# A change to a kernel

A Trainium2 kernel in raw Bass. Each change is traced through the code before it is run; then its result is given, and at the end why.

## The inputs

From the reference program:

~~~python
kernel_name = 'mk_conv_preact_d1_conv_nchw384_r2_6287c4'
_drawn_inputs = setup_inputs
def setup_inputs(seed: int=0):
    np.random.seed(seed)
    _w = jnp.asarray
    def _rec_inputs():
        import jax
        import jax.numpy as jnp
        _gk = jax.random.key(seed)
        x = -0.0001538 + 1 * jax.random.normal(jax.random.fold_in(_gk, 1), (16, 192, 32, 32), jnp.float32)
        return x
    x = _rec_inputs()
    def _L0_conv_setup():
        import jax, jax.numpy as jnp
        import numpy as np
        DIM = 192
        DIM_HEAD = 32
        NUM_HEAD = DIM // DIM_HEAD
        SCALE = DIM_HEAD ** (-0.5)
        key = jax.random.key(seed)
        k1, k2, k3, k4 = jax.random.split(key, 4)
        x = jax.random.normal(k1, (16, DIM, 32, 32), dtype=jnp.float32)
        qkv_w = jax.random.normal(k2, (3 * DIM, DIM), dtype=jnp.float32) * DIM ** (-0.5)
        proj_w = jax.random.normal(k3, (DIM, DIM), dtype=jnp.float32) * DIM ** (-0.5)
        proj_b = jax.random.normal(k4, (DIM,), dtype=jnp.float32) * 0.01
        return {'x': x, 'qkv_w': qkv_w, 'proj_w': proj_w, 'proj_b': proj_b}
    _L0_conv_all = _L0_conv_setup()
    _L0_conv_in = {k: v for k, v in _L0_conv_all.items() if k in ('qkv_w', 'proj_w', 'proj_b')}
    del _L0_conv_all
    return {'x': x, 'L0_conv_qkv_w': _L0_conv_in['qkv_w'], 'L0_conv_proj_w': _L0_conv_in['proj_w'], 'L0_conv_proj_b': _L0_conv_in['proj_b']}
def setup_inputs(seed=0):
    import zlib
    import numpy as np
    out = dict(_drawn_inputs(seed))
    spreads = {}
    factors = {'L0_conv_proj_b': 6.007}
    for name, (base, spread) in spreads.items():
        noise = np.random.default_rng([zlib.crc32(name.encode()), seed]).standard_normal(out[name].shape)
        drawn = base * np.exp(spread * noise) if base else spread * noise
        out[name] = jnp.asarray(drawn.astype(out[name].dtype))
    for name, factor in factors.items():
        out[name] = (out[name] * factor).astype(out[name].dtype)
    return out
~~~

## The kernel

This version passes the check below.

~~~python
from contextlib import ExitStack
from math import sqrt
import numpy as np
import concourse.bass as bass
from concourse import mybir
F32 = mybir.dt.float32
F16 = mybir.dt.float16
ALU = mybir.AluOpType
ACT = mybir.ActivationFunctionType
AX_X = mybir.AxisListType.X
BATCH = 16
C = 192
H = W = 32
N = H * W
HEADS = 6
D = C // HEADS
GROUPS = 32
GROUP = C // GROUPS
EPS = 1e-5
SCALE = D ** -0.5
P = 128
HALF = 512
HALVES = N // HALF
TILES = N // P
PAIRS = HEADS // 2
SLOTS = PAIRS * TILES
CB = C - P
SCORE_UNITS = 4
SCORE_BANKS = 2
MAX_BANKS = 3
MAX_UNITS = SCORE_UNITS * SLOTS // MAX_BANKS
RING = 4
PAIR_RING = 4
OM = C // 2
STACK = 3 * D
SHIFTED = STACK + 2
SHIFT = 2.0 ** 15
LIMIT = 8192.0
XHAT_MAX = sqrt(GROUP * N)
PROJ_LIMIT = 64.0
LEAD = 12
SHIFT_SLOTS = {5: 1, 13: 2, 21: 0}
STATS_AT = ((16, 1), (16, 3), (17, 1), (17, 3))
AGGREGATE_AT = (20, 2)
MEAN_SLOT, VAR_SLOT = 0, 2
XHAT_AT = ((3, 3), (4, 1), (5, 3), (6, 1), (6, 3), (7, 3), (9, 1), (9, 3))
XLO_SLOTS = (8, 10)
QK_FIRST_SLOTS = (12, 13, 14, 15, 16, 17)
QK_SECOND_SLOTS = (17, 19, 22)
V_SECOND_SLOTS = (14, 15, 18, 20)
V_SLOTS = (7, 8, 11, 14)
QK_SLOTS = (12, 16, 19)
QK_LATE_SLOTS = (3, 4, 6)
PROJ_SLOTS = (17, 18, 20, 22)
EXTRA_SLOTS = (*SHIFT_SLOTS, MEAN_SLOT, VAR_SLOT, *V_SLOTS, *QK_SLOTS, *QK_LATE_SLOTS, *PROJ_SLOTS)
assert len(set(EXTRA_SLOTS)) == len(EXTRA_SLOTS)
STACK_SLOTS = {7: 0, 9: 1, 11: 2}
LOAD_SLOT = 10
PAIR = 2
PAIR_COUNTED = PAIR + 3
PAIRS_A_HEAD = TILES // PAIR
HEADS_TAKEN = TILES
SUMS_TAKEN = TILES + 4
SUMS_SPREAD = TILES + 5
INVERTED = TILES + 6
INV_SPREAD = TILES + 7
DIVIDED = TILES + 11
MOVED = (23, 22, 22)
COUNT_UNIT, HEADS_UNIT, SUMS_UNIT = 3, 2, 3
STATS = 9
XHAT = 8
LO = 2
MOVE = 16
ATTN_MOVES = 4
STACK_MOVES = 6
class Step:
    def __init__(self, b, at, extras):
        self.b = b
        self.parity = at % 2
        self.attend = 0 <= at < BATCH
        self.follow = 0 <= at + 1 < BATCH
        self.project_in = 0 <= at + 2 < BATCH
        self.take_stats = 0 <= at + 3 < BATCH
        self.tail = 0 <= at - 1 < BATCH
        self.qk_slots = {-2: QK_FIRST_SLOTS, -1: QK_SECOND_SLOTS}.get(at, QK_SLOTS)
        self.v_slots = V_SECOND_SLOTS if at == -1 else V_SLOTS
        self.late = at >= 0 and self.follow
        self.extras = extras
    def extra(self, s):
        if s in SHIFT_SLOTS and (self.follow if SHIFT_SLOTS[s] == 0 else self.attend):
            return "shift", SHIFT_SLOTS[s]
        if self.project_in and s in (MEAN_SLOT, VAR_SLOT):
            return ("mean", 0) if s == MEAN_SLOT else ("var", 0)
        if self.follow and s in self.v_slots:
            return "v", self.v_slots.index(s)
        if self.project_in and s in self.qk_slots:
            return "qk", self.qk_slots.index(s)
        if self.late and s in QK_LATE_SLOTS:
            return "qk", len(QK_SLOTS) + QK_LATE_SLOTS.index(s)
        if self.tail and s in PROJ_SLOTS:
            return "proj", PROJ_SLOTS.index(s)
        return None
    def maxed(self, s):
        if s < SLOTS - LEAD:
            return (self.b, self.parity, s + LEAD) if self.attend else None
        return (self.b + 1, 1 - self.parity, s + LEAD - SLOTS) if self.follow else None
    def shifted(self, pair):
        return (self.b + 1, 1 - self.parity) if pair == 0 else (self.b, self.parity)
    def made(self, i):
        return (self.b + 2, self.parity) if i < len(self.qk_slots) else (self.b + 1, 1 - self.parity)
    def ordinal(self, slot):
        return self.extras + sum(self.extra(s) is not None for s in range(slot))
    def due(self, s, offset, every):
        at = s - offset
        if at % every == 0 and at >= 0 and self.attend:
            return [(self.b, self.parity, at // every)]
        if at % every == 0 and -SLOTS <= at < 0 and self.tail:
            return [(self.b - 1, 1 - self.parity, (at + SLOTS) // every)]
        return []
    def moved(self, s):
        return [x for p in range(PAIRS) for x in self.due(s, MOVED[p], TILES) if x[2] == p]
SPREAD = 4 * HALF // P
SETUP = 19
LOOP_FIRST, LOOP_END = 1, 13
def run_steps(eng, step):
    extras = 0
    for at in range(-3, LOOP_FIRST):
        st = Step(at, at, extras)
        step(st)
        extras = st.ordinal(SLOTS)
    per = Step(LOOP_FIRST, LOOP_FIRST, 0).ordinal(SLOTS)
    with eng.Fori(0, (LOOP_END - LOOP_FIRST) // 2) as i:
        for k in range(2):
            step(Step(2 * i + (LOOP_FIRST + k), LOOP_FIRST + k, 2 * per * i + (extras + per * k)))
    extras += per * (LOOP_END - LOOP_FIRST)
    for at in range(LOOP_END, BATCH + 1):
        st = Step(at, at, extras)
        step(st)
        extras = st.ordinal(SLOTS)
def due(count):
    return not isinstance(count, int) or count > 0
def group_norm_attention(nc, x, qkv_wT, proj_wT, proj_b, group_mean, identity, out):
    with ExitStack() as ctx:
        def sb(name, shape, dt):
            return ctx.enter_context(nc.sbuf_tensor(name, shape, dt))
        def psum(name, shape):
            return ctx.enter_context(nc.psum_tensor(name, shape, F32))
        def sem(name):
            return ctx.enter_context(nc.semaphore(name))
        scores_ps = psum("scores_ps", [P, SCORE_BANKS, HALF])
        max_ps = psum("max_ps", [P, MAX_BANKS, HALF])
        extra_ps = psum("extra_ps", [P, HALF])
        heads_ps = psum("heads_ps", [P, HALF])
        sums_ps = psum("sums_ps", [P, HALF])
        q_stack = sb("q_stack", [P, 2, HEADS, N], F16)
        k_stack = sb("k_stack", [P, 2, HEADS, N], F16)
        v_sb = sb("v_sb", [P, 2, TILES, C], F32)
        probs = sb("probs", [P, 2, RING, N], F32)
        prob_pairs = sb("prob_pairs", [P, 2, PAIR_RING, N], F32)
        xhat_a_hi = sb("xhat_a_hi", [P, 2, N], F16)
        xhat_a_lo = sb("xhat_a_lo", [P, 2, N], F16)
        xhat_b = sb("xhat_b", [P, 2, N], F16)
        xhat = sb("xhat", [P, 2, N], F32)
        x_sb = sb("x_sb", [P, 2, N], F32)
        qk_hi = sb("qk_hi", [P, 3, N], F16)
        qk_lo = sb("qk_lo", [P, 3, N], F16)
        heads_sb = sb("heads_sb", [P, 2, HALF], F32)
        sums_sb = sb("sums_sb", [P, HALF], F32)
        sums_spread = sb("sums_spread", [P, SPREAD], F32)
        inv_spread = sb("inv_spread", [P, SPREAD], F32)
        inv_rows = nc.dram_tensor("inv_rows", (4, HALF), F32, kind="Internal").ap()
        inv_sb = sb("inv_sb", [P, HALF], F32)
        heads_out = sb("heads_out", [P, HALF], F32)
        heads_hi = sb("heads_hi", [P, HALF], F16)
        heads_lo = sb("heads_lo", [P, HALF], F16)
        attn_a_hi = sb("attn_a_hi", [P, N], F16)
        attn_a_lo = sb("attn_a_lo", [P, N], F16)
        attn_b = sb("attn_b", [P, N], F16)
        x_res = sb("x_res", [OM, 2, N], F32)
        projected = sb("projected", [OM, 2, HALF], F32)
        w_f32 = prob_pairs[:, 0, 0:2, 0:3 * C]
        wp_f32 = prob_pairs[:, 0, 2:4, 0:C]
        w_abs = prob_pairs[:, 1, 0:2, 0:3 * C]
        wp_abs = prob_pairs[:, 1, 2:4, 0:C]
        w_hi = sb("w_hi", [P, 2, 3 * C], F16)
        w_lo = sb("w_lo", [P, 2, 3 * C], F16)
        wp_hi = sb("wp_hi", [P, 2, C], F16)
        wp_lo = sb("wp_lo", [P, 2, C], F16)
        bias = sb("bias", [OM, 2], F32)
        mean_a = sb("mean_a", [P, 2, P], F32)
        mean_b = sb("mean_b", [CB, 2, P], F32)
        ident = sb("ident", [P, P], F32)
        ones = sb("ones", [P, P], F32)
        l1_max = sb("l1_max", [P, 4], F32)
        unscale = sb("unscale", [P, 4], F32)
        rescale = sb("rescale", [P, 4], F32)
        proj_unscale = sb("proj_unscale", [P, 1], F32)
        exp_scale = sb("exp_scale", [P, 1], F32)
        half_stats = sb("half_stats", [P, 2, HALVES, 6], F32)
        chan_stats = sb("chan_stats", [P, 2, 2], F32)
        neg_mu = sb("neg_mu", [P, 2], F32)
        mu_off = sb("mu_off", [P, 2], F32)
        mu_off2 = sb("mu_off2", [P, 2], F32)
        chan_var = sb("chan_var", [P, 2], F32)
        var_eps = sb("var_eps", [P, 2], F32)
        minus_half = sb("minus_half", [P, 2], F32)
        rstd = sb("rstd", [P, 2], F32)
        neg_mu_rstd = sb("neg_mu_rstd", [P, 2], F32)
        half_max = sb("half_max", [P, 2, TILES, HALVES], F32)
        neg_max = sb("neg_max", [P, 2 * TILES], F32)
        shift_rows = sb("shift_rows", [2 * TILES, 2, P], F16)
        const_loaded = sem("const_loaded")
        setup = sem("setup")
        l1_ready = sem("l1_ready")
        shift_set = sem("shift_set")
        x_loaded = sem("x_loaded")
        stats_step = sem("stats_step")
        halves_seen = sem("halves_seen")
        rstd_step = sem("rstd_step")
        xhat_ready = sem("xhat_ready")
        xlo_ready = sem("xlo_ready")
        max_filled = [sem(f"max_filled{i}") for i in range(MAX_BANKS)]
        max_read = [sem(f"max_read{i}") for i in range(MAX_BANKS)]
        extra_filled = sem("extra_filled")
        extra_freed = sem("extra_freed")
        qk_hi_ready = sem("qk_hi_ready")
        stacked = [sem(f"stacked{p}") for p in range(PAIRS)]
        neg_max_ready = sem("neg_max_ready")
        shift_step = sem("shift_step")
        shift_moved = sem("shift_moved")
        scores_ready = sem("scores_ready")
        probs_ready = sem("probs_ready")
        pairs_added = sem("pairs_added")
        heads_done = sem("heads_done")
        sums_done = sem("sums_done")
        heads_taken = sem("heads_taken")
        sums_taken = sem("sums_taken")
        sums_spread_out = sem("sums_spread_out")
        inverted = sem("inverted")
        inv_gathered = sem("inv_gathered")
        inv_broadcast = sem("inv_broadcast")
        divided = sem("divided")
        heads_hi_ready = sem("heads_hi_ready")
        heads_lo_ready = sem("heads_lo_ready")
        proj_taken = sem("proj_taken")
        residual_added = sem("residual_added")
        attn_moved = sem("attn_moved")
        res_loaded = sem("res_loaded")
        y_stored = sem("y_stored")
        block = ctx.enter_context(nc.Block())
        @block.sync
        def _(sp):
            sp.dma_start(w_f32[:, 0, :], qkv_wT[0:P, :]).then_inc(const_loaded, MOVE)
            for r in range(2):
                sp.dma_start(w_f32[CB * r:CB * (r + 1), 1, :], qkv_wT[P:C, :]).then_inc(const_loaded, MOVE)
            sp.dma_start(wp_f32[:, 0, :], proj_wT[0:P, :]).then_inc(const_loaded, MOVE)
            for r in range(2):
                sp.dma_start(wp_f32[CB * r:CB * (r + 1), 1, :], proj_wT[P:C, :]).then_inc(const_loaded, MOVE)
            sp.dma_start(bias[:, :], proj_b).then_inc(const_loaded, MOVE)
            sp.dma_start(ident[:, :], identity).then_inc(const_loaded, MOVE)
            sp.dma_start(mean_a[:, 0, :], group_mean[0:P, 0:P]).then_inc(const_loaded, MOVE)
            sp.dma_start(mean_b[:, 0, :], group_mean[P:C, 0:P]).then_inc(const_loaded, MOVE)
            for r in range(2):
                to = slice(CB * r, CB * (r + 1))
                sp.dma_start(mean_a[:, 1, to], group_mean[0:P, P:C]).then_inc(const_loaded, MOVE)
                sp.dma_start(mean_b[:, 1, to], group_mean[P:C, P:C]).then_inc(const_loaded, MOVE)
            def load_x(j):
                sp.dma_start(x_sb[:, 0, :], x[j, 0:P, :]).then_inc(x_loaded, MOVE)
                for r in range(2):
                    sp.dma_start(x_sb[CB * r:CB * (r + 1), 1, :], x[j, P:C, :]).then_inc(x_loaded, MOVE)
            load_x(0)
            sp.sem_inc(y_stored, MOVE)
            def stack_pair(par, p):
                for stack, row, parts in ((q_stack, 2 * D * p, (qk_hi, qk_lo, qk_hi)),
                                          (k_stack, C + 2 * D * p, (qk_hi, qk_hi, qk_lo))):
                    for n, part in enumerate(parts):
                        sp.dma_start(stack[D * n:D * (n + 1), par, 2 * p:2 * p + 2, :],
                                     part[row % P:row % P + 2 * D, row // P, :]).then_inc(stacked[p], MOVE)
            def step(st):
                b = st.b
                for s in range(SLOTS):
                    if s == QK_FIRST_SLOTS[-1] + 1 and not st.follow and st.project_in:
                        sp.wait_ge(extra_freed, st.ordinal(s))
                        for p in range(PAIRS):
                            stack_pair(st.parity, p)
                    if s in STACK_SLOTS and st.late:
                        sp.wait_ge(extra_freed, st.ordinal(QK_LATE_SLOTS[-1]) + 1)
                        stack_pair(1 - st.parity, STACK_SLOTS[s])
                    if s > 0 and st.extra(s - 1) is not None and st.extra(s - 1)[0] == "shift":
                        p = st.extra(s - 1)[1]
                        j, par = st.shifted(p)
                        sp.wait_ge(shift_step, 2 * (PAIRS * j + p + 1))
                        for part in range(2):
                            sp.dma_start(q_stack[STACK + part:STACK + part + 1, par, 2 * p:2 * p + 2, :],
                                         shift_rows[:, part, :]).then_inc(shift_moved, MOVE)
                    for j, par, p in st.due(s, SUMS_SPREAD, TILES):
                        k = PAIRS * j + p
                        sp.wait_ge(sums_taken, k + 1)
                        sp.dma_start(sums_spread[:, :], sums_sb[0:P:D, :]
                                     ).then_inc(sums_spread_out, MOVE)
                    for j, par, p in st.due(s, INV_SPREAD, TILES):
                        k = PAIRS * j + p
                        sp.wait_ge(inverted, k + 1)
                        sp.dma_start(inv_rows[:, :].rearrange("g (q n) -> (g q) n", n=SPREAD),
                                     inv_spread[:, :]).then_inc(inv_gathered, MOVE)
                        sp.wait_ge(inv_gathered, MOVE * (k + 1))
                        sp.dma_start(inv_sb[:, :], inv_rows[:, :].unsqueeze(1).broadcast_to([4, D, HALF])
                                     ).then_inc(inv_broadcast, MOVE)
                    for j, par, p in st.moved(s):
                        if p == 0 and st.tail:
                            sp.wait_ge(residual_added, 4 * b)
                        else:
                            sp.wait_ge(heads_lo_ready, PAIRS * j + p + 1)
                        for half in range(HALVES):
                            n, rows = slice(HALF * half, HALF * (half + 1)), slice(2 * D * half, 2 * D * (half + 1))
                            for lo, (to, row) in enumerate((((attn_a_hi, 0), (attn_a_lo, 0)),
                                                            ((attn_a_hi, 2 * D), (attn_a_lo, 2 * D)),
                                                            ((attn_b, 0), (attn_b, 2 * D)))[p]):
                                sp.dma_start(to[row:row + 2 * D, n],
                                             (heads_hi, heads_lo)[lo][rows, :]).then_inc(attn_moved, MOVE)
                    if s == 4 and st.tail:
                        sp.wait_ge(y_stored, MOVE * b)
                        sp.dma_start(x_res[:, :, :],
                                     x[b - 1, :, :].rearrange("(t p) n -> p t n", p=OM)).then_inc(res_loaded, MOVE)
                    if s == LOAD_SLOT and st.project_in and not (isinstance(b, int) and b + 3 >= BATCH):
                        sp.wait_ge(xhat_ready, XHAT * (b + 3))
                        load_x(b + 3)
                    if s == SLOTS - 1 and st.tail:
                        sp.wait_ge(residual_added, 4 * b)
                        sp.dma_start(out[b - 1, :, :].rearrange("(t p) n -> p t n", p=OM),
                                     x_res[:, :, :]).then_inc(y_stored, MOVE)
            run_steps(sp, step)
            sp.wait_ge(y_stored, MOVE * (BATCH + 1))
        @block.tensor
        def _(pe):
            pe.wait_ge(setup, 5)
            for i in range(4):
                ps = extra_ps[:, 0:C] if i == 3 else (scores_ps[:, i, 0:C] if i < 2 else max_ps[:, 0, 0:C])
                w = (wp_abs[:, :, :] if i == 3 else w_abs[:, :, C * i:C * (i + 1)])
                pe.matmul(ps, ones[:, :], w[:, 0, :], start=True, stop=False)
                last = pe.matmul(ps, ones[0:CB, :], w[0:CB, 1, :], start=False, stop=True)
            last.then_inc(l1_ready, 1)
            def row_max(st, s, u):
                j, par, s = st.maxed(s)
                p, tile = divmod(s, TILES)
                a, half = divmod(u, 2)
                h = 2 * p + a
                turn, bank = divmod(SCORE_UNITS * s + u, MAX_BANKS)
                g = MAX_UNITS * j + turn
                if tile == 0 and u == 0:
                    pe.wait_ge(stacked[p], MOVE * STACK_MOVES * (j + 1))
                if due(g):
                    pe.wait_ge(max_read[bank], g)
                pe.matmul(max_ps[:, bank, :], q_stack[0:STACK, par, h, P * tile:P * (tile + 1)],
                          k_stack[0:STACK, par, h, HALF * half:HALF * (half + 1)],
                          start=True, stop=True).then_inc(max_filled[bank], 1)
            def fill(st, s, part):
                kind, i = st.extra(s)
                g = st.ordinal(s)
                if part == 0 and due(g):
                    pe.wait_ge(extra_freed, g)
                last = None
                if kind == "shift" and part == 0:
                    pe.wait_ge(neg_max_ready, PAIRS * st.shifted(i)[0] + i + 1)
                    last = pe.transpose(extra_ps[0:2 * TILES, 0:P], neg_max[:, :], ident[:, :])
                elif kind in ("mean", "var") and part == 0:
                    pe.wait_ge(stats_step, STATS * (st.b + 2) + (6 if kind == "mean" else 9))
                    for t in range(2):
                        per_chan = (chan_stats[:, 0, 0:1], chan_stats[0:CB, 1, 0:1]) if kind == "mean" else \
                            (chan_var[:, 0:1], chan_var[0:CB, 1:2])
                        pe.matmul(extra_ps[:, t:t + 1], mean_a[:, t, :], per_chan[0], start=True, stop=False)
                        last = pe.matmul(extra_ps[:, t:t + 1], mean_b[:, t, :], per_chan[1],
                                         start=False, stop=True)
                elif kind == "qk":
                    t, half = divmod(i, 2)
                    j, par = st.made(i)
                    if i == 0 and part == 0:
                        pe.wait_ge(xlo_ready, LO * (j + 1))
                    o, n = slice(P * t, P * (t + 1)), slice(HALF * half, HALF * (half + 1))
                    last = product(part, extra_ps[:, :], w_hi[:, :, o], w_lo[:, :, o], xhat_a_hi[:, par, n],
                                   xhat_a_lo[:, par, n], xhat_b[:, par, n])
                elif kind == "v":
                    par, o = 1 - st.parity, slice(2 * C, 3 * C)
                    n = slice(P * (2 * i + part), P * (2 * i + part + 1))
                    to = extra_ps[:, C * part:C * (part + 1)]
                    pe.matmul(to, xhat_a_hi[:, par, n], w_hi[:, 0, o], start=True, stop=False)
                    pe.matmul(to, xhat_a_hi[:, par, n], w_lo[:, 0, o], start=False, stop=False)
                    pe.matmul(to, xhat_a_lo[:, par, n], w_hi[:, 0, o], start=False, stop=False)
                    pe.matmul(to, xhat_b[:, par, n], w_hi[:, 1, o], start=False, stop=False)
                    second = pe.matmul(to, xhat_b[0:CB, par, n], w_lo[0:CB, 1, o], start=False, stop=True)
                    last = second if part == 1 else None
                elif kind == "proj":
                    t, half = divmod(i, 2)
                    if i == 0 and part == 0:
                        pe.wait_ge(attn_moved, MOVE * ATTN_MOVES * PAIRS * st.b)
                    o, n = slice(OM * t, OM * (t + 1)), slice(HALF * half, HALF * (half + 1))
                    last = product(part, extra_ps[0:OM, :], wp_hi[:, :, o], wp_lo[:, :, o], attn_a_hi[:, n],
                                   attn_a_lo[:, n], attn_b[:, n])
                if last is not None:
                    last.then_inc(extra_filled, 1)
            def product(part, to, hi, lo, a_hi, a_lo, b):
                if part == 0:
                    pe.matmul(to, hi[:, 0, :], a_hi, start=True, stop=False)
                    pe.matmul(to, lo[:, 0, :], a_hi, start=False, stop=False)
                    pe.matmul(to, hi[:, 0, :], a_lo, start=False, stop=False)
                    return None
                pe.matmul(to, hi[:, 1, :], b, start=False, stop=False)
                return pe.matmul(to, lo[0:CB, 1, :], b[0:CB, :], start=False, stop=True)
            def score(st, s, u):
                p, tile = divmod(s, TILES)
                a, half = divmod(u, 2)
                h, g = 2 * p + a, SCORE_UNITS * (SLOTS * st.b + s) + u
                if tile == 0 and u == 0:
                    pe.wait_ge(shift_moved, MOVE * 2 * (PAIRS * st.b + p + 1))
                if due(g - SCORE_BANKS + 1):
                    pe.wait_ge(probs_ready, g - SCORE_BANKS + 1)
                pe.matmul(scores_ps[:, u_bank(s, u), :],
                          k_stack[0:SHIFTED, st.parity, h, P * tile:P * (tile + 1)],
                          q_stack[0:SHIFTED, st.parity, h, HALF * half:HALF * (half + 1)],
                          start=True, stop=True).then_inc(scores_ready, 1)
            def weigh(b, par, s):
                p, tile = divmod(s, TILES)
                pe.wait_ge(probs_ready, SCORE_UNITS * (SLOTS * b + s + 1))
                if tile == 0 and due(PAIRS * b + p):
                    pe.wait_ge(heads_taken, PAIRS * b + p)
                for half in range(HALVES):
                    for a in range(2):
                        at, h = D * (2 * half + a), 2 * p + a
                        last = pe.matmul(heads_ps[at:at + D, :],
                                         v_sb[:, par, tile, D * h:D * (h + 1)],
                                         probs[:, a, s % RING, HALF * half:HALF * (half + 1)],
                                         start=(tile == 0), stop=(tile == TILES - 1))
                last.then_inc(heads_done, 1)
            def count(b, q):
                p, at_pair = divmod(q, PAIRS_A_HEAD)
                pe.wait_ge(pairs_added, 2 * (SLOTS // PAIR * b + q + 1))
                if at_pair == 0 and due(PAIRS * b + p):
                    pe.wait_ge(sums_taken, PAIRS * b + p)
                for half in range(HALVES):
                    for a in range(2):
                        at = D * (2 * half + a)
                        last = pe.matmul(sums_ps[at:at + D, :], ones[:, 0:D],
                                         prob_pairs[:, a, q % PAIR_RING, HALF * half:HALF * (half + 1)],
                                         start=(at_pair == 0), stop=(at_pair == PAIRS_A_HEAD - 1))
                last.then_inc(sums_done, 1)
            pe.wait_ge(setup, SETUP)
            pe.wait_ge(shift_set, 1)
            def step(st):
                for s in range(SLOTS):
                    for u in range(SCORE_UNITS):
                        if st.attend:
                            score(st, s, u)
                        if u == 1:
                            if s == 0 and st.tail:
                                weigh(st.b - 1, 1 - st.parity, SLOTS - 1)
                            elif s > 0 and st.attend:
                                weigh(st.b, st.parity, s - 1)
                        if u >= 2 and st.extra(s) is not None:
                            fill(st, s, u - 2)
                        if u == COUNT_UNIT:
                            for j, par, q in st.due(s, PAIR_COUNTED, PAIR):
                                count(j, q)
                        if st.maxed(s) is not None:
                            row_max(st, s, u)
            run_steps(pe, step)
        @block.scalar
        def _(act):
            def take(st, s):
                kind, i = s > 0 and st.extra(s - 1) or (None, 0)
                if kind in ("qk", "v", "proj"):
                    g = st.ordinal(s - 1)
                    act.wait_ge(extra_filled, g + 1)
                if kind == "qk":
                    t, half = divmod(i, 2)
                    if i == 0 and due(st.b + 2):
                        for p in range(PAIRS):
                            act.wait_ge(stacked[p], MOVE * STACK_MOVES * (st.b + 2))
                    nc.scalar.copy(qk_hi[:, t, HALF * half:HALF * (half + 1)],
                                   extra_ps[:, :]).then_inc(qk_hi_ready, 1)
                elif kind == "v":
                    nc.scalar.copy(v_sb[:, 1 - st.parity, 2 * i:2 * i + 2, :].rearrange("p t c -> p (t c)"),
                                   extra_ps[:, 0:2 * C]).then_inc(extra_freed, 1)
                elif kind == "proj":
                    if i >= 2:
                        act.wait_ge(residual_added, 4 * (st.b - 1) + i - 1)
                    elif i == 0:
                        act.wait_ge(res_loaded, MOVE * st.b)
                    nc.scalar.activation(projected[:, i % 2, :], extra_ps[0:OM, :], ACT.Identity,
                                         bias=bias[:, i // 2:i // 2 + 1], scale=proj_unscale[0:OM, 0:1]
                                         ).then_inc(extra_freed, 1)
            def split_heads(st, s):
                for j, par, p in st.due(s, DIVIDED + 1, TILES):
                    k = PAIRS * j + p
                    act.wait_ge(divided, k + 1)
                    if due(k):
                        act.wait_ge(attn_moved, MOVE * ATTN_MOVES * k)
                    nc.scalar.copy(heads_hi[:, :], heads_out[:, :]).then_inc(heads_hi_ready, 1)
            def normalise(st, k):
                t, hi, half = k // 4, k // 2 % 2, k % 2
                if k == 0:
                    act.wait_ge(rstd_step, 2 * (st.b + 3))
                    if due(st.b + 2):
                        act.wait_ge(xlo_ready, LO * (st.b + 2))
                n = slice(HALF * half, HALF * (half + 1))
                to = (xhat[:, t, n], (xhat_a_hi, xhat_b)[t][:, st.parity, n])[hi]
                nc.scalar.activation(to, x_sb[:, t, n], ACT.Identity, bias=neg_mu_rstd[:, t:t + 1],
                                     scale=rstd[:, t:t + 1]).then_inc(xhat_ready, 1)
            def copy_heads(st, s):
                for j, par, p in st.due(s, HEADS_TAKEN, TILES):
                    k = PAIRS * j + p
                    act.wait_ge(heads_done, TILES * (k + 1))
                    if due(k - 1):
                        act.wait_ge(divided, k - 1)
                    nc.scalar.copy(heads_sb[:, (par + p) % 2, :], heads_ps[:, :]).then_inc(heads_taken, 1)
            def copy_sums(st, s):
                for j, par, p in st.due(s, SUMS_TAKEN, TILES):
                    k = PAIRS * j + p
                    act.wait_ge(sums_done, PAIRS_A_HEAD * (k + 1))
                    if due(k):
                        act.wait_ge(sums_spread_out, MOVE * k)
                    nc.scalar.copy(sums_sb[:, :], sums_ps[:, :]).then_inc(sums_taken, 1)
            def between(st, s, u):
                if u == 1:
                    split_heads(st, s)
                if st.project_in and (s, u) in XHAT_AT:
                    normalise(st, XHAT_AT.index((s, u)))
                if u == HEADS_UNIT:
                    copy_heads(st, s)
                if u == SUMS_UNIT:
                    copy_sums(st, s)
            def step(st):
                for s in range(SLOTS):
                    take(st, s)
                    if st.attend:
                        for u in range(SCORE_UNITS):
                            a, half = divmod(u, 2)
                            g = SCORE_UNITS * (SLOTS * st.b + s) + u
                            if u == 0 and due(SLOTS * st.b + s - RING + 1):
                                act.wait_ge(heads_done, SLOTS * st.b + s - RING + 1)
                                act.wait_ge(pairs_added, 2 * (SLOTS // 2 * st.b + (s - RING) // 2 + 1))
                            act.wait_ge(scores_ready, g + 1)
                            nc.scalar.activation(probs[:, a, s % RING, HALF * half:HALF * (half + 1)],
                                                 scores_ps[:, u_bank(s, u), :], ACT.Exp,
                                                 scale=exp_scale[:, 0:1]).then_inc(probs_ready, 1)
                            between(st, s, u)
                    else:
                        for u in range(SCORE_UNITS):
                            between(st, s, u)
            run_steps(act, step)
        @block.gpsimd
        def _(pool):
            nc.gpsimd.memset(k_stack[STACK:SHIFTED, :, :, :], SHIFT).then_inc(shift_set, 1)
            def step(st):
                for s in range(SLOTS):
                    if st.project_in and s == VAR_SLOT:
                        pool.wait_ge(extra_freed, st.ordinal(s) + 1)
                        nc.gpsimd.tensor_tensor(rstd[:, :], var_eps[:, :], minus_half[:, :],
                                                ALU.pow).then_inc(rstd_step, 1)
                        pool.wait_ge(rstd_step, 2 * (st.b + 2) + 1)
                        nc.gpsimd.tensor_tensor(neg_mu_rstd[:, :], neg_mu[:, :], rstd[:, :],
                                                ALU.mult).then_inc(rstd_step, 1)
                    if st.project_in and s == XLO_SLOTS[0]:
                        pool.wait_ge(xhat_ready, XHAT * (st.b + 2) + XHAT // 2)
                        nc.gpsimd.tensor_tensor(xhat_a_lo[:, st.parity, :], xhat[:, 0, :],
                                                xhat_a_hi[:, st.parity, :], ALU.subtract).then_inc(xlo_ready, 1)
                    if st.project_in and s == XLO_SLOTS[1]:
                        pool.wait_ge(xhat_ready, XHAT * (st.b + 3))
                        if st.attend:
                            pool.wait_ge(pairs_added, 2 * (SLOTS // 2 * st.b + s // 2))
                        else:
                            pool.wait_ge(xlo_ready, 2 * (st.b + 2) + 1)
                        nc.gpsimd.tensor_tensor(xhat_b[CB:P, st.parity, :], xhat[CB:P, 1, :],
                                                xhat_b[CB:P, st.parity, :], ALU.subtract).then_inc(xlo_ready, 1)
                        pool.wait_ge(xlo_ready, 2 * (st.b + 3))
                    for j, par, p in st.due(s, DIVIDED, TILES):
                        k = PAIRS * j + p
                        pool.wait_ge(inv_broadcast, MOVE * (k + 1))
                        if due(k):
                            pool.wait_ge(heads_lo_ready, k)
                        nc.gpsimd.tensor_tensor(heads_out[:, :], heads_sb[:, (par + p) % 2, :], inv_sb[:, :],
                                                ALU.mult).then_inc(divided, 1)
                    for j, par, p in st.due(s, DIVIDED + 2, TILES):
                        k = PAIRS * j + p
                        pool.wait_ge(heads_hi_ready, k + 1)
                        nc.gpsimd.tensor_tensor(heads_lo[:, :], heads_out[:, :], heads_hi[:, :],
                                                ALU.subtract).then_inc(heads_lo_ready, 1)
                    if st.tail and s - 1 in PROJ_SLOTS:
                        i = PROJ_SLOTS.index(s - 1)
                        t, half = divmod(i, 2)
                        pool.wait_ge(extra_freed, st.ordinal(s - 1) + 1)
                        if i == 0:
                            pool.wait_ge(res_loaded, MOVE * st.b)
                        n = slice(HALF * half, HALF * (half + 1))
                        nc.gpsimd.tensor_tensor(x_res[:, t, n], projected[:, i % 2, :], x_res[:, t, n],
                                                ALU.add).then_inc(residual_added, 1)
                    if st.attend and s % 2 == 1:
                        j = s // 2
                        for a in range(2):
                            pool.wait_ge(probs_ready, SCORE_UNITS * (SLOTS * st.b + s) + 2 * (a + 1))
                            counted = SLOTS // PAIR * st.b + j - PAIR_RING + 1
                            if a == 0 and due(counted):
                                pool.wait_ge(sums_done, counted)
                            nc.gpsimd.tensor_tensor(prob_pairs[:, a, j % PAIR_RING, :],
                                                    probs[:, a, (s - 1) % RING, :],
                                                    probs[:, a, s % RING, :], ALU.add).then_inc(pairs_added, 1)
            run_steps(pool, step)
        @block.vector
        def _(dve):
            nc.vector.memset(minus_half[:, :], -0.5)
            nc.vector.memset(ones[:, :], 1.0).then_inc(setup, 1)
            dve.wait_ge(const_loaded, MOVE * 14)
            for t in range(2):
                for w, absolute in ((w_f32, w_abs), (wp_f32, wp_abs)):
                    nc.vector.scalar_tensor_tensor(out=absolute[:, t, :], in0=w[:, t, :], scalar=-1.0,
                                                   in1=w[:, t, :], op0=ALU.mult,
                                                   op1=ALU.max).then_inc(setup, 1)
            dve.wait_ge(l1_ready, 1)
            nc.vector.tensor_reduce(l1_max[:, 0:2], scores_ps[:, 0:2, 0:C], AX_X, ALU.max).then_inc(setup, 1)
            nc.vector.tensor_reduce(l1_max[:, 2:3], max_ps[:, 0, 0:C], AX_X, ALU.max).then_inc(setup, 1)
            nc.vector.tensor_reduce(l1_max[:, 3:4], extra_ps[:, 0:C], AX_X, ALU.max).then_inc(setup, 1)
            dve.wait_ge(setup, 8)
            nc.vector.tensor_scalar(unscale[:, 0:3], l1_max[:, 0:3], XHAT_MAX / LIMIT, 1e-30,
                                    ALU.mult, ALU.max).then_inc(setup, 1)
            nc.vector.tensor_scalar(unscale[:, 3:4], l1_max[:, 3:4], 1.0 / PROJ_LIMIT, 1e-30,
                                    ALU.mult, ALU.max).then_inc(setup, 1)
            dve.wait_ge(setup, 10)
            nc.vector.reciprocal(rescale[:, :], unscale[:, :]).then_inc(setup, 1)
            nc.vector.tensor_scalar(exp_scale[:, :], unscale[:, 0:1], unscale[:, 1:2], SCALE,
                                    ALU.mult, ALU.mult)
            nc.vector.tensor_scalar(proj_unscale[:, :], unscale[:, 2:3], unscale[:, 3:4], None, ALU.mult)
            dve.wait_ge(setup, 11)
            for i in range(3):
                sec = slice(C * i, C * (i + 1))
                nc.vector.tensor_scalar(w_f32[:, :, sec], w_f32[:, :, sec], rescale[:, i:i + 1], None,
                                        ALU.mult).then_inc(setup, 1)
            nc.vector.tensor_scalar(wp_f32[:, :, :], wp_f32[:, :, :], rescale[:, 3:4], None,
                                    ALU.mult).then_inc(setup, 1)
            dve.wait_ge(setup, 15)
            nc.vector.tensor_copy(w_hi[:, :, :], w_f32[:, :, :]).then_inc(setup, 1)
            nc.vector.tensor_copy(wp_hi[:, :, :], wp_f32[:, :, :]).then_inc(setup, 1)
            dve.wait_ge(setup, 17)
            nc.vector.tensor_tensor(w_lo[:, :, :], w_f32[:, :, :], w_hi[:, :, :], ALU.subtract).then_inc(setup, 1)
            nc.vector.tensor_tensor(wp_lo[:, :, :], wp_f32[:, :, :], wp_hi[:, :, :],
                                    ALU.subtract).then_inc(setup, 1)
            def half_statistics(st, n):
                t, half = divmod(n, 2)
                if n == 0:
                    dve.wait_ge(x_loaded, MOVE * 3 * (st.b + 4))
                nc.vector.bn_stats(half_stats[:, t, half, :],
                                   x_sb[:, t, HALF * half:HALF * (half + 1)]).then_inc(stats_step, 1)
            def statistics(st):
                dve.wait_ge(stats_step, STATS * (st.b + 3) + 4)
                dve.sem_inc(halves_seen, 1)
                for t in range(2):
                    nc.vector.bn_aggr(chan_stats[:, t, :],
                                      half_stats[:, t, :, :].rearrange("p a b -> p (a b)")).then_inc(stats_step, 1)
            def row_max(st, s, u):
                j, par, s = st.maxed(s)
                p, tile = divmod(s, TILES)
                a, half = divmod(u, 2)
                k = PAIRS * j + p
                turn, bank = divmod(SCORE_UNITS * s + u, MAX_BANKS)
                dve.wait_ge(max_filled[bank], MAX_UNITS * j + turn + 1)
                if tile == 0 and u == 0 and due(k):
                    dve.wait_ge(neg_max_ready, k)
                nc.vector.tensor_reduce(half_max[:, a, tile, half:half + 1], max_ps[:, bank, :], AX_X,
                                        ALU.max).then_inc(max_read[bank], 1)
            def read(st, s):
                kind, i = st.extra(s)
                g = st.ordinal(s)
                if kind == "shift":
                    k = PAIRS * st.shifted(i)[0] + i
                    dve.wait_ge(extra_filled, g + 1)
                    if due(k):
                        dve.wait_ge(shift_moved, MOVE * 2 * k)
                    turned = extra_ps[0:2 * TILES, 0:P]
                    nc.vector.tensor_scalar(shift_rows[:, 0, :], turned, 1.0 / SHIFT, None,
                                            ALU.mult).then_inc(shift_step, 1)
                    dve.wait_ge(shift_step, 2 * k + 1)
                    nc.vector.scalar_tensor_tensor(out=shift_rows[:, 1, :], in0=turned, scalar=1.0 / SHIFT,
                                                   in1=shift_rows[:, 0, :], op0=ALU.mult,
                                                   op1=ALU.subtract).then_inc(shift_step, 1)
                    dve.wait_ge(shift_step, 2 * k + 2)
                    dve.sem_inc(extra_freed, 1)
                elif kind == "mean":
                    j = st.b + 2
                    dve.wait_ge(extra_filled, g + 1)
                    nc.vector.tensor_tensor(mu_off[:, :], chan_stats[:, :, 0], extra_ps[:, 0:2],
                                            ALU.subtract).then_inc(stats_step, 1)
                    nc.vector.tensor_scalar(neg_mu[:, :], extra_ps[:, 0:2], -1.0, None,
                                            ALU.mult).then_inc(extra_freed, 1)
                    dve.wait_ge(stats_step, STATS * j + 7)
                    nc.vector.tensor_tensor(mu_off2[:, :], mu_off[:, :], mu_off[:, :],
                                            ALU.mult).then_inc(stats_step, 1)
                    dve.wait_ge(stats_step, STATS * j + 8)
                    nc.vector.tensor_tensor(chan_var[:, :], chan_stats[:, :, 1], mu_off2[:, :],
                                            ALU.add).then_inc(stats_step, 1)
                elif kind == "var":
                    dve.wait_ge(extra_filled, g + 1)
                    nc.vector.tensor_scalar(var_eps[:, :], extra_ps[:, 0:2], EPS, None,
                                            ALU.add).then_inc(extra_freed, 1)
                elif kind == "qk":
                    t, half = divmod(i, 2)
                    n = slice(HALF * half, HALF * (half + 1))
                    dve.wait_ge(qk_hi_ready, 6 * st.made(i)[0] + i + 1)
                    nc.vector.tensor_tensor(qk_lo[:, t, n], extra_ps[:, :], qk_hi[:, t, n],
                                            ALU.subtract).then_inc(extra_freed, 1)
            def step(st):
                for s in range(SLOTS):
                    for u in range(SCORE_UNITS):
                        if u == 0 and s > 0 and st.extra(s - 1) is not None:
                            read(st, s - 1)
                        if st.take_stats and (s, u) in STATS_AT:
                            half_statistics(st, STATS_AT.index((s, u)))
                        if st.take_stats and (s, u) == AGGREGATE_AT:
                            statistics(st)
                        if st.maxed(s) is not None:
                            row_max(st, s, u)
                    for j, par, p in st.due(s, INVERTED, TILES):
                        k = PAIRS * j + p
                        dve.wait_ge(sums_spread_out, MOVE * (k + 1))
                        if due(k):
                            dve.wait_ge(inv_gathered, MOVE * k)
                        nc.vector.reciprocal(inv_spread[:, :], sums_spread[:, :]).then_inc(inverted, 1)
                    if st.maxed(s) is not None and st.maxed(s)[2] % TILES == TILES - 1:
                        j, par, at = st.maxed(s)
                        for bank in range(MAX_BANKS):
                            dve.wait_ge(max_read[bank], MAX_UNITS * j
                                        + (SCORE_UNITS * (at + 1) - bank + MAX_BANKS - 1) // MAX_BANKS)
                        nc.vector.tensor_reduce(neg_max[:, :],
                                                half_max[:, :, :, :].rearrange("p a t h -> p (a t) h"),
                                                AX_X, ALU.max, negate=True).then_inc(neg_max_ready, 1)
            run_steps(dve, step)
def u_bank(s, u):
    return (SCORE_UNITS * s + u) % SCORE_BANKS
def kernel(x, L0_conv_qkv_w, L0_conv_proj_w, L0_conv_proj_b):
    import concourse.bacc as bacc
    from concourse.bass_utils import run_bass_kernel_spmd
    channel = np.arange(C) // GROUP
    paired = np.arange(C).reshape(PAIRS, 2, D).transpose(0, 2, 1).reshape(C)
    order = np.concatenate([paired, C + paired, np.arange(2 * C, 3 * C)])
    arrays = {
        "x": np.ascontiguousarray(x).reshape(BATCH, C, N),
        "qkv_wT": np.ascontiguousarray(np.asarray(L0_conv_qkv_w).T[:, order]),
        "proj_wT": np.ascontiguousarray(np.asarray(L0_conv_proj_w).T),
        "proj_b": np.ascontiguousarray(np.asarray(L0_conv_proj_b).reshape(2, OM).T),
        "group_mean": np.where(channel[:, None] == channel[None, :], np.float32(1.0 / GROUP), np.float32(0.0)),
        "identity": np.eye(P, dtype=np.float32),
    }
    nc = bacc.Bacc("TRN2", target_bir_lowering=False, num_devices=1)
    ins = [nc.dram_tensor(name, a.shape, mybir.dt.from_np(a.dtype), kind="ExternalInput").ap()
           for name, a in arrays.items()]
    out = nc.dram_tensor("out", (BATCH, C, N), F32, kind="ExternalOutput").ap()
    group_norm_attention(nc, *ins, out)
    r = run_bass_kernel_spmd(nc, [arrays], core_ids=[0])
    return r.results[0]["out"].reshape(BATCH, C, H, W)
~~~

## The check

Each version is built for the chip and then run in the instruction-level simulator with its race detector on. The run must end, and the outputs must be finite and agree with the reference within bounds. A version can fail by a data race, a semaphore race, a deadlock, NaN or inf, wrong values, a read of memory that it has not written, or a refusal by the build. The simulator fills memory that was never written with NaN and refuses most reads of bytes that still belong to an earlier tile.

## Change 1, to the kernel above

~~~diff
--- before.py
+++ after.py
@@ -30,7 +30,6 @@
 MAX_BANKS = 3
 MAX_UNITS = SCORE_UNITS * SLOTS // MAX_BANKS
 RING = 4
-PAIR_RING = 4
 OM = C // 2
 STACK = 3 * D
 SHIFTED = STACK + 2
@@ -56,17 +55,14 @@
 assert len(set(EXTRA_SLOTS)) == len(EXTRA_SLOTS)
 STACK_SLOTS = {7: 0, 9: 1, 11: 2}
 LOAD_SLOT = 10
-PAIR = 2
-PAIR_COUNTED = PAIR + 3
-PAIRS_A_HEAD = TILES // PAIR
 HEADS_TAKEN = TILES
-SUMS_TAKEN = TILES + 4
-SUMS_SPREAD = TILES + 5
-INVERTED = TILES + 6
-INV_SPREAD = TILES + 7
-DIVIDED = TILES + 11
-MOVED = (23, 22, 22)
-COUNT_UNIT, HEADS_UNIT, SUMS_UNIT = 3, 2, 3
+SUMS_TAKEN = TILES
+SUMS_SPREAD = TILES + 1
+INVERTED = TILES + 2
+INV_SPREAD = TILES + 3
+DIVIDED = TILES + 7
+MOVED = (23, 18, 18)
+HEADS_UNIT, SUMS_UNIT = 2, 3
 STATS = 9
 XHAT = 8
 LO = 2
@@ -156,7 +152,7 @@
         k_stack = sb("k_stack", [P, 2, HEADS, N], F16)
         v_sb = sb("v_sb", [P, 2, TILES, C], F32)
         probs = sb("probs", [P, 2, RING, N], F32)
-        prob_pairs = sb("prob_pairs", [P, 2, PAIR_RING, N], F32)
+        w_setup = sb("w_setup", [P, 2, 4, N], F32)
         xhat_a_hi = sb("xhat_a_hi", [P, 2, N], F16)
         xhat_a_lo = sb("xhat_a_lo", [P, 2, N], F16)
         xhat_b = sb("xhat_b", [P, 2, N], F16)
@@ -178,10 +174,10 @@
         attn_b = sb("attn_b", [P, N], F16)
         x_res = sb("x_res", [OM, 2, N], F32)
         projected = sb("projected", [OM, 2, HALF], F32)
-        w_f32 = prob_pairs[:, 0, 0:2, 0:3 * C]
-        wp_f32 = prob_pairs[:, 0, 2:4, 0:C]
-        w_abs = prob_pairs[:, 1, 0:2, 0:3 * C]
-        wp_abs = prob_pairs[:, 1, 2:4, 0:C]
+        w_f32 = w_setup[:, 0, 0:2, 0:3 * C]
+        wp_f32 = w_setup[:, 0, 2:4, 0:C]
+        w_abs = w_setup[:, 1, 0:2, 0:3 * C]
+        wp_abs = w_setup[:, 1, 2:4, 0:C]
         w_hi = sb("w_hi", [P, 2, 3 * C], F16)
         w_lo = sb("w_lo", [P, 2, 3 * C], F16)
         wp_hi = sb("wp_hi", [P, 2, C], F16)
@@ -230,9 +226,7 @@
         shift_moved = sem("shift_moved")
         scores_ready = sem("scores_ready")
         probs_ready = sem("probs_ready")
-        pairs_added = sem("pairs_added")
         heads_done = sem("heads_done")
-        sums_done = sem("sums_done")
         heads_taken = sem("heads_taken")
         sums_taken = sem("sums_taken")
         sums_spread_out = sem("sums_spread_out")
@@ -423,6 +417,7 @@
                 pe.wait_ge(probs_ready, SCORE_UNITS * (SLOTS * b + s + 1))
                 if tile == 0 and due(PAIRS * b + p):
                     pe.wait_ge(heads_taken, PAIRS * b + p)
+                    pe.wait_ge(sums_taken, PAIRS * b + p)
                 for half in range(HALVES):
                     for a in range(2):
                         at, h = D * (2 * half + a), 2 * p + a
@@ -430,19 +425,13 @@
                                          v_sb[:, par, tile, D * h:D * (h + 1)],
                                          probs[:, a, s % RING, HALF * half:HALF * (half + 1)],
                                          start=(tile == 0), stop=(tile == TILES - 1))
-                last.then_inc(heads_done, 1)
-            def count(b, q):
-                p, at_pair = divmod(q, PAIRS_A_HEAD)
-                pe.wait_ge(pairs_added, 2 * (SLOTS // PAIR * b + q + 1))
-                if at_pair == 0 and due(PAIRS * b + p):
-                    pe.wait_ge(sums_taken, PAIRS * b + p)
                 for half in range(HALVES):
                     for a in range(2):
                         at = D * (2 * half + a)
                         last = pe.matmul(sums_ps[at:at + D, :], ones[:, 0:D],
-                                         prob_pairs[:, a, q % PAIR_RING, HALF * half:HALF * (half + 1)],
-                                         start=(at_pair == 0), stop=(at_pair == PAIRS_A_HEAD - 1))
-                last.then_inc(sums_done, 1)
+                                         probs[:, a, s % RING, HALF * half:HALF * (half + 1)],
+                                         start=(tile == 0), stop=(tile == TILES - 1))
+                last.then_inc(heads_done, 1)
             pe.wait_ge(setup, SETUP)
             pe.wait_ge(shift_set, 1)
             def step(st):
@@ -457,9 +446,6 @@
                                 weigh(st.b, st.parity, s - 1)
                         if u >= 2 and st.extra(s) is not None:
                             fill(st, s, u - 2)
-                        if u == COUNT_UNIT:
-                            for j, par, q in st.due(s, PAIR_COUNTED, PAIR):
-                                count(j, q)
                         if st.maxed(s) is not None:
                             row_max(st, s, u)
             run_steps(pe, step)
@@ -515,7 +501,7 @@
             def copy_sums(st, s):
                 for j, par, p in st.due(s, SUMS_TAKEN, TILES):
                     k = PAIRS * j + p
-                    act.wait_ge(sums_done, PAIRS_A_HEAD * (k + 1))
+                    act.wait_ge(heads_done, TILES * (k + 1))
                     if due(k):
                         act.wait_ge(sums_spread_out, MOVE * k)
                     nc.scalar.copy(sums_sb[:, :], sums_ps[:, :]).then_inc(sums_taken, 1)
@@ -537,7 +523,6 @@
                             g = SCORE_UNITS * (SLOTS * st.b + s) + u
                             if u == 0 and due(SLOTS * st.b + s - RING + 1):
                                 act.wait_ge(heads_done, SLOTS * st.b + s - RING + 1)
-                                act.wait_ge(pairs_added, 2 * (SLOTS // 2 * st.b + (s - RING) // 2 + 1))
                             act.wait_ge(scores_ready, g + 1)
                             nc.scalar.activation(probs[:, a, s % RING, HALF * half:HALF * (half + 1)],
                                                  scores_ps[:, u_bank(s, u), :], ACT.Exp,
@@ -565,10 +550,9 @@
                                                 xhat_a_hi[:, st.parity, :], ALU.subtract).then_inc(xlo_ready, 1)
                     if st.project_in and s == XLO_SLOTS[1]:
                         pool.wait_ge(xhat_ready, XHAT * (st.b + 3))
-                        if st.attend:
-                            pool.wait_ge(pairs_added, 2 * (SLOTS // 2 * st.b + s // 2))
-                        else:
-                            pool.wait_ge(xlo_ready, 2 * (st.b + 2) + 1)
+                        pool.wait_ge(xlo_ready, 2 * (st.b + 2) + 1)
+                        if st.tail:
+                            pool.wait_ge(heads_lo_ready, PAIRS * st.b)
                         nc.gpsimd.tensor_tensor(xhat_b[CB:P, st.parity, :], xhat[CB:P, 1, :],
                                                 xhat_b[CB:P, st.parity, :], ALU.subtract).then_inc(xlo_ready, 1)
                         pool.wait_ge(xlo_ready, 2 * (st.b + 3))
@@ -593,16 +577,6 @@
                         n = slice(HALF * half, HALF * (half + 1))
                         nc.gpsimd.tensor_tensor(x_res[:, t, n], projected[:, i % 2, :], x_res[:, t, n],
                                                 ALU.add).then_inc(residual_added, 1)
-                    if st.attend and s % 2 == 1:
-                        j = s // 2
-                        for a in range(2):
-                            pool.wait_ge(probs_ready, SCORE_UNITS * (SLOTS * st.b + s) + 2 * (a + 1))
-                            counted = SLOTS // PAIR * st.b + j - PAIR_RING + 1
-                            if a == 0 and due(counted):
-                                pool.wait_ge(sums_done, counted)
-                            nc.gpsimd.tensor_tensor(prob_pairs[:, a, j % PAIR_RING, :],
-                                                    probs[:, a, (s - 1) % RING, :],
-                                                    probs[:, a, s % RING, :], ALU.add).then_inc(pairs_added, 1)
             run_steps(pool, step)
         @block.vector
         def _(dve):
~~~

### Trace

1. Hunks in order.
 - Constants: `PAIR_RING`, `PAIR`, `PAIR_COUNTED`, `PAIRS_A_HEAD` and `COUNT_UNIT` go. `SUMS_TAKEN` goes 12→8, `SUMS_SPREAD` 13→9, `INVERTED` 14→10, `INV_SPREAD` 15→11, `DIVIDED` 19→15, and `MOVED` becomes (23,18,18).
 - SBUF: `prob_pairs` becomes `w_setup` of the same shape, and the four setup views point at it.
 - Semaphores `pairs_added` and `sums_done` go.
 - PE: `weigh` also waits on `sums_taken` and adds four `sums_ps` matmuls reading `probs`; `count` and its call go.
 - ACT: `copy_sums` waits on `heads_done`; the `pairs_added` wait before Exp goes.
 - Pool: the wait before the `xhat_b` subtract changes; the pair adds go.

2. Space and setup. `[P,2,4,N]` F32 is 32 KiB a partition in both versions, so the total is unchanged. The views are written by the same SP DMAs and DVE ops before being read: `const_loaded` 14·16, then the `setup` counts. `w_setup` is not touched in the loop.

3. Sums arithmetic. `ones[:, 0:D]` against `probs[:, a, s % RING, half]` gives 32 equal rows at partitions 32·(2·half+a). `start=(tile == 0)` and `stop=(tile == TILES - 1)` cover 8 tiles instead of 4 pairs, which is the same sum. `sums_ps` has its own bank (2+3+1+1+1=8). Each output lies in its own quadrant, so one start does not clear another's bits. The operands are fp32 in SBUF. `sums_sb[0:P:D]` still picks the four rows.

4. Probs ring. Does ACT overwrite `probs` while a reader remains? The only reader is now `weigh`. Its `heads_done` increment sits on the last sums matmul, and the Trainium skill's tensor page says MATMULs complete in program order. ACT at slot s waits `heads_done >= 24b+s-3`, which covers `weigh(s-4)`. At b=0, s=4 it waits 1, for slot 0. Closed.

5. PSUM turnover. Pair 0: `weigh(7)` is issued in slot 8 at u=1 and `heads_done` becomes 8. ACT copies heads at slot 8 u=2 and sums at u=3, both waiting for 8. `weigh(8)` in slot 9 u=1 waits `heads_taken` 1 and `sums_taken` 1. ACT needs only `score(8,3)`, already issued, so there is no cycle. Pair 2 is copied in slot 0 of the next step, after `weigh(b-1,...,23)` at u=1; the next tile 0 is slot 1. In step 16 slot 0 the else branch runs the same `between`. PE and ACT do not share these banks at once.

6. New times in a step. The divide is at slots 15, 23 and next 7; the hi copy at 16, next 0 and next 8; the lo subtract at 17, next 1 and next 9; sums spread at 9, 17 and next 1; reciprocal at the ends of 10, 18 and next 2; inverse DMAs at 11, 19 and next 3. Moves: p=0 with 23 gives slot 23; p=1 with 18 gives at=-16, next slot 2; p=2 gives at=-8, next slot 10. The `x[2] == p` filter drops s=18 for p=1. Each pair moves once, in order.

7. Is `inv_rows` or `inv_sb` overwritten for k=1 while k=0 is used? SP slot 19 waits `inverted` 2, behind the spread, behind `sums_taken` 2. ACT's `copy_sums` for k=1 is slot 16 u=3, and `split_heads` for k=0 is slot 16 u=1, waiting `divided` 1. Pool's divide for k=0 had waited `inv_broadcast` 16 and read `inv_sb`. Before the change both stood at slot 20, so the relation is kept. For k=2 both are slot 0, for k=3 both slot 8. This also keeps one broadcast in flight on `inv_broadcast`.

8. `sums_sb` and spread buffers. `copy_sums` k waits `sums_spread_out >= 16k`. `sums_spread` k+1 is issued by SP after it waited `inverted` k+1. `inv_spread` is rewritten behind `inv_gathered >= 16k`. Closed.

9. `heads_sb`. Pool's divide waits `inv_broadcast`; who orders it after `copy_heads`? ACT issues `copy_heads` at u=2 and `copy_sums` at u=3, four slots closer than before. In step 16 no Exp stands between. The Trainium skill calls the ACT queue strict FIFO, and the sums copy carries the chain onward; this relies on in-order ACT completion, as with a gap of any size. Overwrite: `copy_heads` k=2 at next slot 0 waits `divided` 1, from slot 15; k=3 waits 2, from slot 23.

10. `heads_out`, `heads_hi`, `heads_lo`. The divide k waits `heads_lo_ready` k, which followed `heads_hi_ready` k. The hi copy k waits `attn_moved >= 64k`. The lo subtract waits `heads_hi_ready` k+1 and so inherits that. The p=0 move in a tail step waits only `residual_added` 4b: does that cover the p=0 lo subtract? Pool's slot 23 runs the p=1 divide first, waiting `heads_lo_ready` 3b+1, and then the fourth residual. It is covered explicitly.

11. Attention buffers. The p=1 move at slot 2 of step b writes `attn_a_*` rows 64–127. The projection of batch b-2 read them in step b-1. SP waited `residual_added` at slot 23 of that step, so those reads are done. PE at slot 17 waits all 12b·16 of `attn_moved`; the last of those moves is at slot 10. Each move follows `attn_moved >= 64k` through `heads_hi_ready`, or through the projection for p=0, so no two groups mix in the count.

12. Cycles. ACT slot 0 u=1 waits for the move of SP slot 23, which waits for Pool's slot 23 residual; that needs ACT's take at slot 23, already issued, and SP slot 19. ACT slot 8 u=1 needs Pool slot 7, SP slot 3 and the move at SP slot 2, behind Pool slot 1 and ACT slot 0. ACT slot 16 u=1 needs Pool slot 15, SP slot 11 and DVE end of slot 10; SP slot 10 needs `xhat_ready` from ACT (9,3) and Pool slot 9. All sources are earlier slots. DVE end of slot 2 needs SP slot 1 and ACT slot 0 u=3. No cycle.

13. Pool `xhat_b` subtract. It waits `xlo_ready >= 2(b+2)+1`: at b=-2 that is 1, set at slot 8. With a tail it waits `heads_lo_ready` 3b, and the subtract for k=3b-1 was issued at slot 9. Both are earlier Pool work, reachable. At b=0 there is no tail.

14. Orders lost with `pairs_added`. ACT learned Pool progress from it. `xhat` rewrite is covered by `xlo_ready` LO·(b+2). `projected` for i≥2 is covered by `residual_added`, and i=0,1 by `res_loaded`, behind `y_stored` and `residual_added` 4b. `rstd` rewrite is covered by Pool's `xhat_ready` wait at slot 10. DVE's rewrite of `neg_mu` and `var_eps` follows ACT's `rstd_step` wait through the extra-bank chain. `minus_half` reaches Pool through `extra_freed`. Nothing is left bare.

15. Weighing. No fault was found. The riskiest access is the next write of `inv_rows` and `inv_sb` on the earlier schedule; it is closed by `act.wait_ge(divided, k + 1)` in `split_heads`, still before `copy_sums` in the same slot. The new `sums_ps` write is closed by `pe.wait_ge(sums_taken, PAIRS * b + p)`. The forecast is a pass.

Verdict before the run: it passes the check (chance of passing: 91 in 100).

### Result

The version passed the check. It also gave the right result on a Trainium2 chip.

## Why change 1 passed

A near version failed with a data race:

~~~text
RaceCondition: Serialization hazard (Pool instruction with Q7 core 4 reading SBUF partitions 64-79 then Pool instruction with Q7 core 0 reading SBUF partitions 64-79): the earlier instruction is Pool instruction #27 and engine Pool is only synchronized with Pool instructions through #26 when the current instruction issues; two Q7 cores both reading, or both writing, the same 16 SBUF partitions at the same time can corrupt data and hang the Pool engine (seen on trn2 hardware). Make the Pool engine wait for the earlier instruction's completion before it issues the current one.
Earlier instruction:
[cut]
~~~

From that version to this one:

~~~diff
--- before.py
+++ after.py
@@ -63,5 +63,5 @@
 DIVIDED = TILES + 7
 MOVED = (23, 18, 18)
-HEADS_UNIT, SUMS_UNIT = 3, 2
+HEADS_UNIT, SUMS_UNIT = 2, 3
 STATS = 9
 XHAT = 8
@@ -552,4 +552,6 @@
                         pool.wait_ge(xhat_ready, XHAT * (st.b + 3))
                         pool.wait_ge(xlo_ready, 2 * (st.b + 2) + 1)
+                        if st.tail:
+                            pool.wait_ge(heads_lo_ready, PAIRS * st.b)
                         nc.gpsimd.tensor_tensor(xhat_b[CB:P, st.parity, :], xhat[CB:P, 1, :],
                                                 xhat_b[CB:P, st.parity, :], ALU.subtract).then_inc(xlo_ready, 1)
~~~

The Pool queue is the weak point. `heads_lo` is computed at slot 9 over partitions 0–127. At slot 10 the `xhat_b[CB:P, ...]` subtract starts at partition 64. Since cores are counted from the start partition, core 4 reads 64–79 in the first instruction and core 0 reads 64–79 in the second. The message states the rule: Pool must wait for the earlier instruction's completion before issuing the second. The Trainium skill's GPSIMD page likewise says consecutive Pool instructions are no barrier between cores.

In the old kernel `pool.wait_ge(pairs_added, 2 * (SLOTS // 2 * st.b + s // 2))` waited on the pair adds of slot 9, the last Pool work there. The change deletes those adds. The remaining `xlo_ready` wait covers Pool's work only through the slot 8 subtract. `pool.wait_ge(heads_lo_ready, PAIRS * st.b)` closes the gap: the slot 9 subtract has k = 3(b-1)+2, so its increment brings the count to 3b. With no tail, slot 9 has no Pool compute instruction.

The near version lacks this wait and failed on cores 4 and 0 at partitions 64–79. The instructions are cut from the message, so #27 is likely a `heads_lo` subtract. The other changed line, `HEADS_UNIT, SUMS_UNIT`, only swaps two ACT copies and adds no wait on Pool, so it does not mend the reported hazard.

The trace in hindsight. The forecast was right. Step 13 touched the deciding wait and matched it correctly to k=3b-1 at slot 9, but tested only that it is reachable. It never stated the hazard of two Q7 cores on the same partitions, so the pass was reached without its main reason, and step 15 ranked another access as riskiest. One value is wrong: step 14 has `projected` for i=0,1 "behind `y_stored` and `residual_added` 4b". The load at slot 4 of step b waits `y_stored` 16b, whose latest store, in step b-1, waited `residual_added` 4(b-1). That is the count needed, so the conclusion stands. The run settles that no cycle or unordered access was reported on the earlier slot schedule.

To carry over. When Pool instructions and their semaphore are removed, check each remaining Pool instruction that starts at a different partition from the one before it, and find a wait on the completion of that immediately preceding instruction, not just an older one.
